# A change to a kernel

A Trainium2 kernel in Tile for eight cores. Each change is traced through the code before it is run; then its result is given, and at the end why.

## The inputs

From the reference program:

~~~python
kernel_name = 'mk_adaln_d1_jaxref_r8_2129ae'
~~~

The reference program's inputs, by name, type and shape, before any split over the cores:

~~~text
L0_attn_x: bfloat16 [32, 256, 128]
L0_attn_conv_w: bfloat16 [4, 1, 128]
L0_attn_conv_b: bfloat16 [128]
L0_attn_Wp: bfloat16 [128, 128]
L0_attn_bp: bfloat16 [128]
L0_attn_Ws: bfloat16 [128, 64]
L0_attn_bs: bfloat16 [64]
L0_attn_A_log: bfloat16 [64]
L0_attn_dt_log: bfloat16 [64]
L0_attn_Wo: bfloat16 [64, 128]
L0_attn_bo: bfloat16 [128]
L0_ffn_Wr: bfloat16 [128, 64]
L0_ffn_br: bfloat16 [64]
L0_ffn_Wup: bfloat16 [64, 128, 32]
L0_ffn_bup: bfloat16 [64, 32]
L0_ffn_Wgate: bfloat16 [64, 128, 32]
L0_ffn_bgate: bfloat16 [64, 32]
L0_ffn_Wdown: bfloat16 [64, 32, 128]
L0_ffn_bdown: bfloat16 [64, 128]
L0_c: bfloat16 [32, 128]
L0_wmod: bfloat16 [128, 768]
~~~

## The kernel

This version passes the check below.

~~~python
from contextlib import ExitStack
import numpy as np
import concourse.bass as bass
from concourse import mybir
F32 = mybir.dt.float32
BF = mybir.dt.bfloat16
I32 = mybir.dt.int32
AF = mybir.ActivationFunctionType
OP = mybir.AluOpType
AX = mybir.AxisListType
ET = mybir.EngineType
GRID = [-2.2, -1.5, -0.8, -0.5, -0.2, -0.13, -0.075, -0.048,
        -0.015, 0.019, 0.063, 0.2, 0.3, 0.46, 1.0, 1.9]
K = len(GRID)
KV, KP = 8, 2
GROUPS = [list(range(8))]
LNEXP = "natural_log_exp_and_others"
SILU = "silu_and_others"
def input_shard_spec():
    eight = ("core_a", "core_b", "hbm")
    return {"L0_attn_x": (eight, None, None), "L0_c": (eight, None)}
def kernel(tc, ins, outs):
    nc = tc.nc
    V, S, G, T = nc.vector, nc.scalar, nc.gpsimd, nc.tensor
    out = outs[0]
    x = ins["L0_attn_x"]
    with tc.sbuf_pool(name="w", bufs=1) as wp, tc.sbuf_pool(name="rot", bufs=3) as rot, \
            ExitStack() as stack, tc.tile_pool(name="dr", bufs=1, space=bass.MemoryType.DRAM) as dr, \
            tc.manual_schedule(engines={ET.PE, ET.Activation, ET.DVE, ET.Pool, ET.SP}):
        def sb(name, shape, dt=F32):
            return wp.tile(shape, dt, name=name)
        psa = tc.psum_pool(name="psa", bufs=1)
        pools = [psa.__enter__()]
        def bank(name, n=512, dt=F32, tag="a", bufs=7):
            return pools[0].tile([128, n], dt, name=name, tag=tag, bufs=bufs)
        def big(name):
            return pools[1].tile([128, 2, 512], F32, name=name, tag="big", bufs=3)
        def small(name, n=512, dt=F32):
            return pools[1].tile([128, n], dt, name=name, tag="sm", bufs=2) if len(pools) > 1 else bank(name, n, dt)
        def row(name):
            return ins[name].rearrange("(o n) -> o n", o=1)
        class Gather:
            def __init__(self, dst):
                self.dst = dst
                self.ctx = tc.collective(replica_groups=GROUPS, shared_outs=[dst], sems=1)
                self.cc = self.ctx.__enter__()
                self.n = 0
            def send(self, dst, src):
                self.cc.remote_dma_broadcast_einops(dst, src, remote_sem=self.cc.sems[0], repeat="R p f -> S p R f")
                self.n += 16
            def wait(self):
                self.cc.wait_inc(self.cc.sems[0], self.n, acquire=[self.dst])
                self.ctx.__exit__(None, None, None)
        S.preload_act_table_set(LNEXP)
        y, a, g = nc.sync, nc.scalar, nc.gpsimd
        rowsA = sb("rowsA", [16, 128], BF)
        V.memset(rowsA[:], 0.0)
        epst = sb("epst", [128, 1])
        V.memset(epst[:], 1e-5)
        xs = sb("xs", [128, 4, 2, 128], BF)
        rowsB = sb("rowsB", [32, 128], BF)
        rowsC = sb("rowsC", [4, 128], BF)
        wmod = sb("wmod", [128, 768], BF)
        wpj = sb("wpj", [128, 2, 64], BF)
        ws = sb("ws", [128, 64], BF)
        wo2 = sb("wo2", [128, 128], BF)
        wr = sb("wr", [128, 64], BF)
        br1 = sb("br1", [1, 64], BF)
        bob = sb("bob", [1, 128], BF)
        bdn = sb("bdn", [128, 128], BF)
        wup = sb("wup", [128, 16, 4, 32], BF)
        wgt = sb("wgt", [128, 16, 4, 32], BF)
        wdn = sb("wdn", [128, 16, 128], BF)
        a.dma_start(out=rowsC[:], in_=ins["L0_c"][:, :])
        for half, eng in ((0, y), (1, a)):
            eng.dma_start(out=xs[:, 2 * half:2 * half + 2].rearrange("p b j d -> p b (j d)"),
                          in_=x[2 * half:2 * half + 2].rearrange("b (p j) d -> p b (j d)", j=2))
        y.dma_start(out=wmod[:], in_=ins["L0_wmod"][:, :])
        y.dma_start(out=rowsA[0:4, :], in_=ins["L0_attn_conv_w"].rearrange("k o d -> (k o) d"))
        a.dma_start(out=rowsA[4:5, :], in_=row("L0_attn_conv_b"))
        y.dma_start(out=rowsA[5:7, 0:64], in_=ins["L0_attn_bp"].rearrange("(c n) -> c n", c=2))
        a.dma_start(out=rowsA[7:8, 0:64], in_=row("L0_attn_bs"))
        y.dma_start(out=rowsA[8:9, 0:64], in_=row("L0_attn_A_log"))
        a.dma_start(out=rowsA[9:10, 0:64], in_=row("L0_attn_dt_log"))
        y.dma_start(out=wpj[:], in_=ins["L0_attn_Wp"].rearrange("d (c n) -> d c n", c=2))
        y.dma_start(out=ws[:], in_=ins["L0_attn_Ws"][:, :])
        y.dma_start(out=wo2[0:64, :], in_=ins["L0_attn_Wo"][:, :])
        y.dma_start(out=wo2[64:128, :], in_=ins["L0_attn_Wo"][:, :])
        y.dma_start(out=bob[:], in_=row("L0_attn_bo"))
        y.dma_start(out=br1[:], in_=row("L0_ffn_br"))
        y.dma_start(out=wr[:], in_=ins["L0_ffn_Wr"][:, :])
        y.dma_start(out=rowsB[0:16, :].rearrange("g (e h) -> g e h", e=4), in_=ins["L0_ffn_bup"].rearrange("(e g) h -> g e h", e=4))
        y.dma_start(out=rowsB[16:32, :].rearrange("g (e h) -> g e h", e=4), in_=ins["L0_ffn_bgate"].rearrange("(e g) h -> g e h", e=4))
        for e in range(4):
            sl = slice(e * 16, e * 16 + 16)
            y.dma_start(out=wup[:, :, e, :], in_=ins["L0_ffn_Wup"][sl].rearrange("g d h -> d g h"))
            y.dma_start(out=wgt[:, :, e, :], in_=ins["L0_ffn_Wgate"][sl].rearrange("g d h -> d g h"))
        for e in range(4):
            y.dma_start(out=wdn[e * 32:e * 32 + 32], in_=ins["L0_ffn_Wdown"][e * 16:e * 16 + 16].rearrange("g h d -> h g d"))
        for h in range(2):
            y.dma_start(out=bdn[h * 64:h * 64 + 64, :], in_=ins["L0_ffn_bdown"][:, :])
        iot = sb("iot", [128, 128], I32)
        G.iota(iot[:], [[1, 128]], base=128, channel_multiplier=-1)
        ones1 = sb("ones1", [1, 512], BF)
        G.memset(ones1[:], 1.0)
        warm = sb("warm", [128, 512], BF)
        G.memset(warm[:], 0.0)
        hT = sb("hT", [128, 4, 260], BF)
        G.memset(hT[:, :, 0:3], 0.0)
        addc = sb("addc", [128, 24])
        G.memset(addc[:], 0.0)
        G.memset(addc[:, 4:8], 1.0)
        G.memset(addc[:, 12:16], 1.0)
        onesf = sb("onesf", [128, 128])
        G.memset(onesf[:], 1.0)
        identb = sb("identb", [128, 128], BF)
        V.tensor_scalar(identb[:], iot[:], 128.0, None, OP.is_equal)
        m64 = sb("m64", [128, 128], I32)
        V.tensor_single_scalar(m64[:], iot[:], 63, OP.bitwise_and)
        hsum = sb("hsum", [128, 128], F32)
        V.tensor_scalar(hsum[:], m64[:], 0.0, None, OP.is_equal)
        identf = sb("identf", [128, 128], F32)
        V.tensor_scalar(identf[:], iot[:], 128.0, None, OP.is_equal)
        def ln_stats(mv, st, src):
            for i in range(4):
                V.bn_stats(st[:, i, :], src(i))
            for i in range(4):
                V.bn_aggr(mv[:, i, :], st[:, i, :])
        def ln_rs(rs, mv):
            S.activation(rs[:], mv[:, :, 1], AF.Ln, bias=epst[:, 0:1])
            S.activation(rs[:], rs[:], AF.Exp, scale=-0.5)
        def ln_nm(nm, mv, rs):
            V.scalar_tensor_tensor(nm[:], mv[:, :, 0], -1.0, rs[:], OP.mult, OP.mult)
        L = {}
        for n in ("a0", "a1", "b0", "b1"):
            L[n] = (sb("mv" + n, [128, 4, 2]), sb("st" + n, [128, 4, 6]), sb("rs" + n, [128, 4]), sb("nm" + n, [128, 4]))
        wps = bank("wps", tag="heat", bufs=1)
        def heat(n):
            for i in range(n):
                T.matmul(wps[:], lhsT=warm[:, 0:128], rhs=warm[:], start=True, stop=True)
        def bn(mv, st, src):
            for i in range(4):
                V.bn_stats(st[:, i, :], src(i))
        def aggr(mv, st):
            for i in range(4):
                V.bn_aggr(mv[:, i, :], st[:, i, :])
        def srcx(half):
            return lambda i: xs[:, 2 * half + i // 2, i % 2, :]
        (mv0, st0, rs0, nm0), (mv1, st1, rs1, nm1) = L["a0"], L["a1"]
        heat(5)
        cpc = small("cpc", 4, BF)
        T.transpose(cpc[:, 0:4], rowsC[:], identb[0:4, 0:4])
        bn(mv0, st0, srcx(0))
        cT = sb("cT", [128, 4])
        V.tensor_copy(cT[:], cpc[:, 0:4])
        sil = sb("sil", [128, 4])
        S.activation(sil[:], cT[:], AF.Exp, scale=-1.0)
        aggr(mv0, st0)
        ln_rs(rs0, mv0)
        V.tensor_scalar(sil[:], sil[:], 1.0, None, OP.add)
        V.bn_stats(st1[:, 0, :], srcx(1)(0))
        V.reciprocal(sil[:], sil[:])
        V.bn_stats(st1[:, 1, :], srcx(1)(1))
        V.tensor_tensor(sil[:], sil[:], cT[:], OP.mult)
        V.bn_stats(st1[:, 2, :], srcx(1)(2))
        V.bn_stats(st1[:, 3, :], srcx(1)(3))
        aggr(mv1, st1)
        ln_rs(rs1, mv1)
        wmf = sb("wmf", [128, 768])
        G.tensor_copy(wmf[:, 0:256], wmod[:, 0:256])
        S.copy(wmf[:, 256:512], wmod[:, 256:512])
        G.tensor_copy(wmf[:, 512:768], wmod[:, 512:768])
        mps = small("mps", 8)
        mps2 = small("mps2", 16)
        order = (0, 1, 3, 4, 2, 5)
        def modmm(js):
            for j in js:
                q = order[j]
                T.matmul((mps if j < 2 else mps2)[:, 4 * (j if j < 2 else j - 2):4 * (j if j < 2 else j - 2) + 4], lhsT=wmf[:, q * 128:(q + 1) * 128], rhs=sil[:], start=True, stop=True)
        heat(6)
        modmm((0, 1))
        heat(4)
        modc = sb("modc", [128, 24])
        ln_nm(nm0, mv0, rs0)
        xh = sb("xh", [128, 8, 128], BF)
        ptA = [bank(f"ptA{i}", 512, BF) for i in range(2)]
        def norm(eng, dst, src, rs, nm, i):
            if eng is S:
                S.activation(dst, src, AF.Identity, scale=rs[:, i:i + 1], bias=nm[:, i:i + 1])
            else:
                eng.tensor_scalar(dst, src, rs[:, i:i + 1], nm[:, i:i + 1], OP.mult, OP.add)
        for half in range(2):
            mv, st, rs, nm = L[f"a{half}"]
            if half:
                ln_nm(nm1, mv1, rs1)
            for i in range(4):
                s = 4 * half + i
                norm((V, S, V, G)[i], xh[:, s, :], xs[:, s // 2, s % 2, :], rs, nm, i)
        V.tensor_tensor(modc[:, 0:8], mps[:, 0:8], addc[:, 0:8], OP.add)
        cpa = small("cpa", 16, BF)
        T.transpose(cpa[:, 0:16], rowsA[:], identb[0:16, 0:16])
        for half in range(2):
            for i in range(4):
                b = 2 * half + i // 2
                T.transpose(ptA[b % 2][:, (b // 2) * 256 + (i % 2) * 128:(b // 2) * 256 + (i % 2) * 128 + 128],
                            xh[:, 4 * half + i, :], identb[:])
        heat(3)
        cols = sb("cols", [128, 16])
        V.tensor_copy(cols[:], cpa[:, 0:16])
        wpk = sb("wpk", [128, 4, 2, 64], BF)
        cbcol = sb("cbcol", [128, 1], BF)
        for k in (0, 1):
            G.tensor_scalar(wpk[:, k], wpj[:], cols[:, k:k + 1], 0.0, OP.mult, OP.add)
        for b in range(4):
            src = ptA[b % 2][:, (b // 2) * 256:(b // 2) * 256 + 256].rearrange("d (j p) -> d p j", j=2)
            dst = hT[:, b, 3:259].rearrange("d (p j) -> d p j", j=2)
            if b % 2 == 0:
                S.activation(dst, src, AF.Identity, scale=modc[:, 4 + b:5 + b], bias=modc[:, b:b + 1])
            else:
                V.tensor_scalar(dst, src, modc[:, 4 + b:5 + b], modc[:, b:b + 1], OP.mult, OP.add)
            if b == 1:
                for k in (2, 3):
                    V.tensor_scalar(wpk[:, k], wpj[:], cols[:, k:k + 1], None, OP.mult)
                V.tensor_copy(cbcol[:], cols[:, 4:5])
        S.preload_act_table_set("softplus")
        pB = [small("pB"), small("pC")]
        pU = small("pU")
        def proj(dst, w, k0, kn):
            for half in range(2):
                for k in range(kn):
                    T.matmul(dst[half * 64:half * 64 + 64], lhsT=w(k),
                             rhs=hT[:, 2 * half:2 * half + 2, k0 + k:k0 + k + 256],
                             start=(k == 0), stop=(k == kn - 1))
        bps = small("bps", 7)
        T.matmul(bps[:, 0:5], lhsT=hsum[:], rhs=cols[:, 5:10], start=True, stop=True)
        for c in range(2):
            for half in range(2):
                T.matmul(bps[half * 64:half * 64 + 64, 5 + c:6 + c], lhsT=wpj[:, c, :], rhs=cbcol[:], start=True, stop=True)
        proj(pB[0][:], lambda k: wpk[:, k, 0, :], 0, 4)
        modmm((4, 5, 2, 3))
        proj(pU[:], lambda k: ws[:], 3, 1)
        proj(pB[1][:], lambda k: wpk[:, k, 1, :], 0, 4)
        vec = sb("vec", [128, 7])
        V.tensor_copy(vec[:], bps[:, 0:7])
        bcv = sb("bcv", [128, 2])
        V.tensor_tensor(bcv[:], vec[:, 5:7], vec[:, 0:2], OP.add)
        spl = sb("spl", [128, 2])
        S.activation(spl[:], vec[:, 3:5], AF.Softplus)
        dec = sb("dec", [128, 1])
        V.tensor_tensor(dec[:], spl[:, 0:1], spl[:, 1:2], OP.mult)
        V.tensor_scalar(dec[:], dec[:], -1.0, 1.0, OP.mult, OP.add)
        d0 = rot.tile([128, 512], F32, name="d0", tag="tA", bufs=4)
        V.tensor_scalar(d0[:], warm[:], dec[:, 0:1], None, OP.add)
        V.memset(d0[:, 256:257], 0.0)
        V.tensor_tensor(modc[:, 8:24], mps2[:, 0:16], addc[:, 8:24], OP.add)
        gcl = sb("gcl", [128, 8])
        gtm = sb("gtm", [128, 8])
        V.tensor_scalar(gtm[:], modc[:, 16:24], 0.0, 2.0, OP.is_ge, OP.mult)
        V.scalar_tensor_tensor(gcl[:], modc[:, 16:24], -1.0, modc[:, 16:24], OP.mult, OP.max)
        V.tensor_scalar(gcl[:], gcl[:], 0.25, None, OP.max)
        V.scalar_tensor_tensor(gcl[:], gtm[:], -1.0, gcl[:], OP.add, OP.mult)
        dg = sb("dg", [128, 4, 128])
        for b in range(4):
            (G if b < 2 else V).tensor_scalar(dg[:, b, :], identf[:], gcl[:, b:b + 1], 0.0, OP.mult, OP.add)
        gps = small("gps")
        for b in range(4):
            T.matmul(gps[:, b * 128:(b + 1) * 128], lhsT=onesf[:], rhs=dg[:, b, :], start=True, stop=True)
        spB = rot.tile([128, 512], F32, name="spB", tag="tA", bufs=4)
        S.activation(spB[:], pB[0][:], AF.Softplus, bias=bcv[:, 0:1])
        gab = sb("gab", [128, 512])
        S.preload_act_table_set(SILU)
        S.copy(gab[:], gps[:])
        d1 = rot.tile([128, 512], F32, name="d1", tag="tA", bufs=4)
        V.scalar_tensor_tensor(d1[:], pU[:], vec[:, 2:3], spB[:], OP.add, OP.mult)
        stt = rot.tile([128, 512], F32, name="stt", tag="tA", bufs=4)
        V.tensor_tensor_scan(stt[:], d0[:], d1[:], 0.0, OP.mult, OP.add)
        thC = rot.tile([128, 512], F32, name="thC", tag="tA", bufs=4)
        S.activation(thC[:], pB[1][:], AF.Tanh, bias=bcv[:, 1:2])
        S.preload_act_table_set(LNEXP)
        wob = sb("wob", [128, 2, 128], BF)
        for half in range(2):
            hs = slice(half * 64, half * 64 + 64)
            V.scalar_tensor_tensor(wob[hs], wo2[hs, :].unsqueeze(1).to_broadcast([64, 2, 128]), spl[hs, 1:2],
                                   gab[hs, half * 256:half * 256 + 256].rearrange("p (b d) -> p b d", b=2),
                                   OP.mult, OP.mult)
        gbo = sb("gbo", [1, 4, 128], BF)
        G.tensor_tensor(gbo[:], gab[0:1, :].rearrange("p (b d) -> p b d", b=4),
                        bob[:].unsqueeze(1).to_broadcast([1, 4, 128]), OP.mult)
        yT = sb("yT", [128, 512], BF)
        V.tensor_tensor(yT[:], stt[:], thC[:], OP.mult)
        cpb = small("cpb", 32, BF)
        T.transpose(cpb[:, 0:32], rowsB[:], identb[0:32, 0:32])
        bug = sb("bug", [128, 32])
        heat(8)
        pidx = sb("pidx", [128, 1], I32)
        G.iota(pidx[:], [[0, 1]], base=0, channel_multiplier=1)
        jcol = sb("jcol", [128, 1])
        G.tensor_scalar(jcol[:], pidx[:], 64.0, 1.0, OP.is_ge, OP.mult)
        sgn = sb("sgn", [128, 1])
        G.tensor_scalar(sgn[:], jcol[:], 2.0, -1.0, OP.mult, OP.add)
        dcol = sb("dcol", [128, 128])
        G.tensor_scalar(dcol[:], hsum[:], sgn[:, 0:1], 0.0, OP.mult, OP.add)
        eye2 = sb("eye2", [128, 64])
        G.tensor_copy(eye2[:], hsum[:, 0:64])
        hcol = sb("hcol", [128, 2], BF)
        G.memset(hcol[:, 0:1], 1.0)
        G.memset(hcol[:, 1:2], -0.5)
        c256 = sb("c256", [1, 16], BF)
        G.memset(c256[:], 256.0)
        gf = sb("gf", [128, K])
        for i in range(K):
            G.memset(gf[:, i:i + 1], float(np.exp(GRID[i])) / 8.0)
        grid = sb("grid", [128, K + 2])
        G.memset(grid[:, 0:1], 0.0)
        G.memset(grid[:, K + 1:K + 2], 1.0)
        cd = sb("cd", [128, 2 * K + 3])
        G.memset(cd[:, 0:1], 4096.0)
        G.memset(cd[:, K + 1:K + 2], 0.0)
        V.tensor_copy(bug[:], cpb[:, 0:32])
        iota32 = sb("iota32", [128, 32])
        G.iota(iota32[:], [[1, 32]], base=1, channel_multiplier=0, allow_small_or_imprecise_dtypes=True)
        ones64 = sb("ones64", [128, 1], BF)
        G.memset(ones64[:], 1.0)
        pa = [small(f"pa{i}") for i in range(2)]
        x2 = sb("x2", [128, 2, 512])
        for half in range(2):
            hs = slice(half * 64, half * 64 + 64)
            for i in range(4):
                s = 4 * half + i
                b, j = s // 2, s % 2
                o = pa[half][:, i * 128:(i + 1) * 128]
                lhs = yT[hs, (b % 2) * 256:(b % 2) * 256 + 256].rearrange("n (p j) -> n j p", j=2)[:, j, :]
                T.matmul(o, lhsT=ones1[:, 0:128], rhs=gbo[:, b, :], start=True, stop=False)
                T.matmul(o, lhsT=lhs, rhs=wob[hs, b % 2, :], start=False, stop=True)
        xh2 = sb("xh2", [128, 8, 128], BF)
        h2T = sb("h2T", [128, 8, 128], BF)
        ptB, lg = {}, {}
        esb = sb("esb", [128, 4, 2, 64])
        psm = sb("psm", [128, 4, 2, 64])
        mx = sb("mx", [128, 2, 4])
        sme = sb("sme", [128, 2, 4])
        def resid(half):
            V.tensor_tensor(x2[:, half, :], pa[half][:], xs[:, 2 * half:2 * half + 2].rearrange("p b j d -> p (b j d)"), OP.add)
        def src2(half):
            return lambda i: x2[:, half, i * 128:(i + 1) * 128]
        def norm2(half):
            mv, st, rs, nm = L[f"b{half}"]
            ln_nm(nm, mv, rs)
            for bb in range(2):
                ptB[half, bb] = small(f"ptB{half}{bb}", 256, BF)
            for i in range(4):
                s = 4 * half + i
                norm((V, S, G, V)[i], xh2[:, s, :], src2(half)(i), rs, nm, i)
                T.transpose(ptB[half, i // 2][:, (i % 2) * 128:(i % 2) * 128 + 128], xh2[:, s, :], identb[:])
        def mod2(half, bb):
            b = 2 * half + bb
            dst = h2T[:, 2 * b:2 * b + 2, :].rearrange("d j p -> d (j p)")
            src = ptB[half, bb][:]
            if bb == 1:
                S.activation(dst, src, AF.Identity, scale=modc[:, 12 + b:13 + b], bias=modc[:, 8 + b:9 + b])
            else:
                V.tensor_scalar(dst, src, modc[:, 12 + b:13 + b], modc[:, 8 + b:9 + b], OP.mult, OP.add)
        def logits(half):
            lg[half] = small(f"lg{half}", 256)
            for i in range(4):
                s = 4 * half + i
                o = lg[half][:, i * 64:(i + 1) * 64]
                T.matmul(o, lhsT=ones1[:, 0:128], rhs=br1[:], start=True, stop=False)
                T.matmul(o, lhsT=h2T[:, s, :], rhs=wr[:], start=False, stop=True)
        def maxes(half):
            V.tensor_reduce(mx[:, half], lg[half][:].rearrange("p (k e) -> p k e", k=4), AX.X, OP.max)
            V.tensor_scalar(mx[:, half], mx[:, half], -1.0, None, OP.mult)
        def exps(half):
            for i in range(4):
                S.activation(esb[:, i, half, :], lg[half][:, i * 64:(i + 1) * 64], AF.Exp, bias=mx[:, half, i:i + 1],
                             accum_out=sme[:, half, i:i + 1])
        def softmax(half):
            V.reciprocal(sme[:, half], sme[:, half])
            V.tensor_tensor(psm[:, :, half, :], esb[:, :, half, :],
                            sme[:, half].unsqueeze(2).to_broadcast([128, 4, 64]), OP.mult)
        hh = sb("hh", [128, 16, 1024], BF)
        sua = [None] * 16
        h2f = h2T[:].rearrange("d s p -> d (s p)")
        ups, gas = iter(range(16)), iter(range(16))
        def ffmm(name, w, g_):
            p = big(f"{name}{g_}")
            for t in range(2):
                T.matmul(p[:, t], lhsT=w[:, g_].rearrange("d e h -> d (e h)"),
                         rhs=h2f[:, t * 512:(t + 1) * 512], start=True, stop=True)
            return p[:].rearrange("p t n -> p (t n)")
        def up(n=1):
            for g_ in [q for _, q in zip(range(n), ups)]:
                sua[g_] = rot.tile([128, 1024], BF, name=f"su{g_}", tag="su", bufs=10)
                S.activation(sua[g_][:], ffmm("pu", wup, g_), AF.Silu, bias=bug[:, g_:g_ + 1])
        def gv(n=1):
            for g_ in [q for _, q in zip(range(n), gas)]:
                V.scalar_tensor_tensor(hh[:, g_, :], ffmm("pg", wgt, g_), bug[:, 16 + g_:17 + g_], sua[g_][:],
                                       OP.add, OP.mult)
        def ga(eng, n=1):
            for g_ in [q for _, q in zip(range(n), gas)]:
                gt = rot.tile([128, 1024], BF, name="gt")
                S.activation(gt[:], ffmm("pg", wgt, g_), AF.Identity, bias=bug[:, 16 + g_:17 + g_])
                eng.tensor_tensor(hh[:, g_, :], gt[:], sua[g_][:], OP.mult)
        ev1 = sb("ev1", [128, 8, 1])
        ex1 = Gather(ev1[:])
        (mv0, st0, rs0, nm0), (mv1, st1, rs1, nm1) = L["b0"], L["b1"]
        resid(0)
        bn(mv0, st0, src2(0))
        aggr(mv0, st0)
        ln_rs(rs0, mv0)
        resid(1)
        heat(5)
        norm2(0)
        bn(mv1, st1, src2(1))
        mod2(0, 1)
        mod2(0, 0)
        aggr(mv1, st1)
        ln_rs(rs1, mv1)
        logits(0)
        heat(3)
        norm2(1)
        maxes(0)
        exps(0)
        mod2(1, 0)
        mod2(1, 1)
        logits(1)
        softmax(0)
        m8 = sb("m8", [128, 2, 8])
        pz = sb("pz", [128, 64])
        V.max(m8[:, 0, :], psm[:, 0, 0, :])
        V.match_replace(pz[:], m8[:, 0, :], psm[:, 0, 0, :], -1.0)
        maxes(1)
        exps(1)
        V.max(m8[:, 1, :], pz[:])
        q1 = small("q1", 1)
        T.matmul(q1[:], lhsT=onesf[:], rhs=m8[:, 1, 7:8], start=True, stop=True)
        vl = sb("vl", [128, 1])
        V.tensor_scalar(vl[:], q1[:], 1.0 / 128.0, None, OP.mult)
        ex1.send(ev1[:], vl[:])
        ex1.wait()
        S.preload_act_table_set(SILU)
        softmax(1)
        psa.__exit__(None, None, None)
        pools.append(stack.enter_context(tc.psum_pool(name="psb", bufs=2, reuse_waits="tile")))
        vb = sb("vb", [128, 1])
        V.tensor_reduce(vb[:], ev1[:].rearrange("p r f -> p (r f)"), AX.X, OP.add)
        V.tensor_scalar(grid[:, 1:K + 1], gf[:], vb[:, 0:1], 0.9999999, OP.mult, OP.min)
        ev2 = sb("ev2", [128, 8, K])
        ex2 = Gather(ev2[:])
        cl = small("cl", K)
        src = psm[:].rearrange("p k h e -> p (k h e)")
        kinds = [V] * KV + [G] * KP + [S] * (K - KV - KP)
        for i in sorted(range(K), key=lambda i: (0.4 * i if kinds[i] is V else 1.4 * (i - KV + 1) if kinds[i] is G else 0.62 * (i - KV - KP + 1))):
            eng = kinds[i]
            mk = rot.tile([128, 4, 128], BF, name="mk" + ("S" if eng is S else "V"), tag="mk" + ("S" if eng is S else "V"), bufs=6)
            dst = mk[:].rearrange("p k m -> p (k m)")
            if eng is S:
                S.activation(dst, src, AF.Sign, bias=grid[:, i + 1:i + 2], scale=-1.0)
            else:
                eng.tensor_scalar(dst, src, grid[:, i + 1:i + 2], 1.0, OP.is_ge, OP.mult)
            for k in range(4):
                T.matmul(cl[:, i:i + 1], lhsT=mk[:, k, :], rhs=hcol[:, 1:2] if eng is S else hcol[:, 0:1],
                         start=(k == 0), stop=(k == 3 and eng is not S))
            if eng is S:
                T.matmul(cl[:, i:i + 1], lhsT=ones1[:, 0:128], rhs=c256[:, 0:1], start=False, stop=True)
        cls = sb("cls", [128, K])
        V.tensor_copy(cls[:], cl[:])
        ex2.send(ev2[:], cls[:])
        ex2.wait()
        pp = small("pp", 512)
        for k in range(4):
            T.transpose(pp[:, k * 128:(k + 1) * 128], psm[:, k].rearrange("p h e -> p (h e)"), identf[:])
        up(2)
        P = sb("P", [128, 512])
        ptot = sb("ptot", [128, 1])
        V.tensor_scalar(P[:], pp[:], 1.0, None, OP.mult, OP.add, accum_out=ptot[:])
        N1 = K + 1
        dvg = sb("dvg", [128, N1])
        V.tensor_tensor(dvg[:], grid[:, 1:N1 + 1], grid[:, 0:N1], OP.subtract)
        csx = cd[:, 0:K + 2]
        V.tensor_reduce(csx[:, 1:K + 1], ev2[:].rearrange("p r f -> p f r"), AX.X, OP.add)
        V.scalar_tensor_tensor(cd[:, K + 2:2 * K + 3], csx[:, 0:N1], 2.0 ** -11, csx[:, 1:N1 + 1], OP.add, OP.subtract)
        q3 = small("q3", 4 * N1 + 2)
        T.matmul(q3[:, 0:2 * N1 + 1], lhsT=onesf[:], rhs=cd[:], start=True, stop=True)
        T.matmul(q3[:, 2 * N1 + 1:4 * N1 + 2], lhsT=hsum[:], rhs=cd[:], start=True, stop=True)
        ctv, dct = q3[:, 0:N1], q3[:, N1 + 1:2 * N1 + 1]
        cev, dce = q3[:, 2 * N1 + 1:3 * N1 + 1], q3[:, 3 * N1 + 2:4 * N1 + 2]
        ev3 = sb("ev3", [128, 8, 2, 10])
        ex3 = Gather(ev3[:])
        up(2)
        rct = sb("rct", [128, N1])
        V.reciprocal(rct[:], dct)
        ft = sb("ft", [128, N1])
        V.scalar_tensor_tensor(ft[:], ctv, -131072.0, rct[:], OP.add, OP.mult)
        rce = sb("rce", [128, N1])
        V.reciprocal(rce[:], dce)
        V.tensor_scalar(ft[:], ft[:], 0.0, 1.0, OP.max, OP.min)
        cv = sb("cv", [128, 1])
        V.scalar_tensor_tensor(ft[:], ft[:], 1.0, dce, OP.mult, OP.mult, accum_out=cv[:])
        k0 = sb("k0", [128, 1])
        V.tensor_scalar(k0[:], cv[:], -1.0 / 64.0, 127.5 + 8388608.0, OP.mult, OP.add)
        V.tensor_scalar(k0[:], k0[:], 8388608.0, 64.0, OP.subtract, OP.mult)
        ca = sb("ca", [128, N1])
        V.tensor_scalar(ca[:], cev, k0[:, 0:1], None, OP.subtract)
        fu = sb("fu", [128, 2, N1])
        V.scalar_tensor_tensor(fu[:, 0, :], ca[:], 16.0, rce[:], OP.add, OP.mult)
        V.scalar_tensor_tensor(fu[:, 1, :], ca[:], -48.0, rce[:], OP.add, OP.mult)
        V.tensor_scalar(fu[:], fu[:], 0.0, 1.0, OP.max, OP.min)
        u2 = sb("u2", [128, 2])
        for j in range(2):
            V.scalar_tensor_tensor(fu[:, j, :], fu[:, j, :], 1.0, dvg[:], OP.mult, OP.mult, accum_out=u2[:, j:j + 1])
        q5 = small("q5", 1)
        T.matmul(q5[:], lhsT=onesf[:], rhs=k0[:], start=True, stop=True)
        ls = sb("ls", [128, 2, 10])
        for j in range(2):
            mk = rot.tile([128, 512], F32, name="mk", bufs=2)
            V.scalar_tensor_tensor(mk[:], P[:], u2[:, j:j + 1], P[:], OP.is_lt, OP.mult, accum_out=ls[:, j, 9:10])
            V.max(ls[:, j, 0:8], mk[:])
            scr = rot.tile([128, 512], BF, name="scrA", bufs=2)
            S.activation(scr[:], P[:], AF.Sign, bias=u2[:, j:j + 1], scale=-1.0, accum_out=ls[:, j, 8:9])
            V.tensor_tensor(ls[:, j, 9:10], ptot[:], ls[:, j, 9:10], OP.subtract)
        for j in range(2):
            for h in range(2):
                ex3.send(ev3[j * 64:j * 64 + 64, :, h, :], ls[h * 64:h * 64 + 64, j, :])
        ex3.wait()
        sumF = sb("sumF", [128, 1])
        V.tensor_scalar(sumF[:], q5[:], 1.0 / 128.0, None, OP.mult)
        kj = sb("kj", [128, 1])
        V.scalar_tensor_tensor(kj[:], jcol[:], 64.0, k0[:], OP.mult, OP.add)
        gv(1)
        ga(G, 2)
        up(1)
        ga(G, 1)
        up(2)
        ev3f = ev3[:].rearrange("p r h f -> p (r h) f")
        srt = sb("srt", [128, 32])
        cand = sb("cand", [128, 16, 8])
        V.max(srt[:, 0:8], ev3f[:, :, 0:8])
        V.match_replace(cand[:], srt[:, 0:8], ev3f[:, :, 0:8], -1.0)
        agg = sb("agg", [128, 2])
        V.tensor_reduce(agg[:], ev3f[:, :, 8:10].rearrange("p a f -> p f a"), AX.X, OP.add)
        V.max(srt[:, 8:16], cand[:])
        cu = sb("cu", [128, 1])
        V.tensor_scalar(cu[:], agg[:, 0:1], -0.5, 4096.0, OP.mult, OP.add)
        V.match_replace(cand[:], srt[:, 8:16], cand[:], -1.0)
        rr = sb("rr", [128, 1])
        V.tensor_tensor(rr[:], kj[:], cu[:], OP.subtract)
        spre = agg[:, 1:2]
        V.max(srt[:, 16:24], cand[:])
        V.tensor_scalar(rr[:], rr[:], 0.0, 32.0, OP.max, OP.min)
        dpre = sb("dpre", [128, 64])
        V.tensor_scalar(dpre[:], dcol[:, 0:64], spre, None, OP.mult)
        V.match_replace(cand[:], srt[:, 16:24], cand[:], -1.0)
        rz = sb("rz", [128, 1])
        V.tensor_scalar(rz[:], rr[:], 0.5, 2.0, OP.is_lt, OP.mult)
        V.max(srt[:, 24:32], cand[:])
        junk = sb("junk", [128, 32])
        sl32 = sb("sl32", [128, 1])
        V.scalar_tensor_tensor(junk[:], iota32[:], rr[:, 0:1], srt[:], OP.is_le, OP.mult, accum_out=sl32[:])
        junk2 = sb("junk2", [128, 32])
        tht = sb("tht", [128, 1])
        V.scalar_tensor_tensor(junk2[:], iota32[:], rr[:, 0:1], srt[:], OP.is_equal, OP.mult, accum_out=tht[:])
        sd = sb("sd", [128, 64])
        V.scalar_tensor_tensor(sd[:], dcol[:, 0:64], sl32[:, 0:1], dpre[:], OP.mult, OP.add)
        q6 = small("q6", 64)
        T.matmul(q6[:], lhsT=onesf[:], rhs=sd[:], start=True, stop=True)
        V.scalar_tensor_tensor(tht[:], tht[:], 1.0 - 2.0 ** -22, rz[:], OP.mult, OP.add)
        th2 = sb("th2", [128, 2])
        V.tensor_tensor(th2[:, 1:2], tht[:], jcol[:], OP.mult)
        V.tensor_tensor(th2[:, 0:1], tht[:], th2[:, 1:2], OP.subtract)
        q7 = small("q7", 2)
        T.matmul(q7[:], lhsT=hsum[:], rhs=th2[:], start=True, stop=True)
        up(1)
        gj = sb("gj", [128, 64])
        ng = sb("ng", [128, 1])
        gcol = sb("gcol", [128, 1])
        V.scalar_tensor_tensor(gj[:], q6[:], 1.0, eye2[:], OP.mult, OP.mult, accum_out=gcol[:])
        V.tensor_scalar(gj[:], q6[:], gcol[:, 0:1], None, OP.is_gt, OP.add, accum_out=ng[:])
        tq = sb("tq", [128, 2])
        V.tensor_copy(tq[:], q7[:, 0:2])
        V.tensor_tensor(tq[:, 1:2], tq[:, 1:2], tq[:, 0:1], OP.subtract)
        se = sb("se", [128, 1])
        V.tensor_scalar(se[:], ng[:], sumF[:, 0:1], 2048.0, OP.add, OP.is_lt)
        th = sb("th", [128, 1])
        V.scalar_tensor_tensor(th[:], se[:], tq[:, 1:2], tq[:, 0:1], OP.mult, OP.add)
        fsT = sb("fsT", [128, 512], BF)
        V.scalar_tensor_tensor(fsT[:], P[:], th[:, 0:1], P[:], OP.is_ge, OP.mult)
        fsd = [dr.tile([64, 512], BF, name=f"fsd{h}") for h in range(2)]
        fxa = sb("fxa", [128, 2, 16, 512], BF)
        for h in range(2):
            (y, a)[h].dma_start(out=fsd[h][:], in_=fsT[h * 64:h * 64 + 64, :])
        for h in range(2):
            for q in range(4):
                sl = slice(4 * q, 4 * q + 4)
                y.dma_start(out=fxa[:, h, sl, :],
                            in_=fsd[h][:].rearrange("(e g) t -> e g t", e=4)[:, sl].rearrange("e g t -> e (g t)")
                            .unsqueeze(1).to_broadcast([4, 32, 2048]))
        for i in range(8):
            up(1)
            gv(1)
            if i % 3 == 1:
                ga(G, 1)
        gv(16)
        rinv = sb("rinv", [128, 8])
        for h in range(2):
            hs = slice(h * 64, h * 64 + 64)
            rsp = small(f"rsp{h}", 4)
            for k in range(4):
                T.matmul(rsp[:, k:k + 1], lhsT=fsT[hs, k * 128:k * 128 + 128], rhs=ones64[hs, :], start=True, stop=True)
            V.tensor_scalar(rinv[:, 4 * h:4 * h + 4], rsp[:, 0:4], 1e-6, None, OP.add)
        V.reciprocal(rinv[:], rinv[:])
        full = sb("full", [128, 2, 8, 512], BF)
        for h in range(2):
            hs = slice(h * 64, h * 64 + 64)
            exo = Gather(full[:, h])
            acc = small(f"acc{h}")
            T.matmul(acc[:], lhsT=bdn[hs, :], rhs=fsT[hs, :], start=True, stop=False)
            for q in range(8):
                hm = rot.tile([128, 2, 512], BF, name="hm", bufs=5)
                eng = G if q == 4 else V
                eng.tensor_tensor(hm[:], hh[:, 2 * q:2 * q + 2, h * 512:(h + 1) * 512], fxa[:, h, 2 * q:2 * q + 2, :], OP.mult)
                for t in range(2):
                    T.matmul(acc[:], lhsT=wdn[:, 2 * q + t, :], rhs=hm[:, t], start=False, stop=(q == 7 and t == 1))
            yb = sb(f"yb{h}", [128, 512], BF)
            for bb in range(2):
                b = 2 * h + bb
                S.activation(yb[:, bb * 256:bb * 256 + 256], acc[:, bb * 256:bb * 256 + 256], AF.Identity, scale=gcl[:, 4 + b:5 + b])
            pt = small(f"pt{h}", 512, BF)
            ob = sb(f"ob{h}", [128, 512], BF)
            for k in range(4):
                ks = slice(k * 128, (k + 1) * 128)
                T.transpose(pt[:, ks], yb[:, ks], identb[:])
            for k in range(4):
                ks = slice(k * 128, (k + 1) * 128)
                V.scalar_tensor_tensor(ob[:, ks], pt[:, ks], rinv[:, 4 * h + k:4 * h + k + 1], x2[:, h, ks], OP.mult, OP.add)
            exo.send(full[:, h], ob[:])
            exo.wait()
            ov = out.rearrange("(r b) (p j) d -> p r b (j d)", b=4, j=2)
            for bb in range(2):
                (y, a)[bb].dma_start(out=ov[:, :, 2 * h + bb], in_=full[:, h, :, bb * 256:bb * 256 + 256])
~~~

## The check

Each version is built for the chip and then run in the instruction-level simulator with its race detector on. The run must end, and the outputs must be finite and agree with the reference within bounds. A version can fail by a data race, a semaphore race, a deadlock, NaN or inf, wrong values, a read of memory that it has not written, or a refusal by the build. The simulator fills memory that was never written with NaN and refuses most reads of bytes that still belong to an earlier tile. Tile gives a tile its slot at its first write; tiles of one tag take their slots in the order in which the code first writes them, while other ready work may be reordered; a deadlock over slots is found when the kernel is built.

## Change 1, to the kernel above

~~~diff
--- before.py
+++ after.py
@@ -12,7 +12,7 @@
 GRID = [-2.2, -1.5, -0.8, -0.5, -0.2, -0.13, -0.075, -0.048,
         -0.015, 0.019, 0.063, 0.2, 0.3, 0.46, 1.0, 1.9]
 K = len(GRID)
-KV, KP = 8, 2
+KV, KP = 9, 1
 GROUPS = [list(range(8))]
 LNEXP = "natural_log_exp_and_others"
 SILU = "silu_and_others"
@@ -381,26 +381,33 @@
         hh = sb("hh", [128, 16, 1024], BF)
         sua = [None] * 16
         h2f = h2T[:].rearrange("d s p -> d (s p)")
-        ups, gas = iter(range(16)), iter(range(16))
+        uq, gq, un, gn = [], [], iter(range(16)), iter(range(16))
         def ffmm(name, w, g_):
             p = big(f"{name}{g_}")
             for t in range(2):
                 T.matmul(p[:, t], lhsT=w[:, g_].rearrange("d e h -> d (e h)"),
                          rhs=h2f[:, t * 512:(t + 1) * 512], start=True, stop=True)
             return p[:].rearrange("p t n -> p (t n)")
-        def up(n=1):
-            for g_ in [q for _, q in zip(range(n), ups)]:
-                sua[g_] = rot.tile([128, 1024], BF, name=f"su{g_}", tag="su", bufs=10)
-                S.activation(sua[g_][:], ffmm("pu", wup, g_), AF.Silu, bias=bug[:, g_:g_ + 1])
-        def gv(n=1):
-            for g_ in [q for _, q in zip(range(n), gas)]:
-                V.scalar_tensor_tensor(hh[:, g_, :], ffmm("pg", wgt, g_), bug[:, 16 + g_:17 + g_], sua[g_][:],
-                                       OP.add, OP.mult)
-        def ga(eng, n=1):
-            for g_ in [q for _, q in zip(range(n), gas)]:
-                gt = rot.tile([128, 1024], BF, name="gt")
-                S.activation(gt[:], ffmm("pg", wgt, g_), AF.Identity, bias=bug[:, 16 + g_:17 + g_])
-                eng.tensor_tensor(hh[:, g_, :], gt[:], sua[g_][:], OP.mult)
+        def ffn(steps):
+            for c in steps.replace(" ", ""):
+                if c == "u":
+                    g_ = next(un)
+                    uq.append((g_, ffmm("pu", wup, g_)))
+                elif c == "g":
+                    g_ = next(gn)
+                    gq.append((g_, ffmm("pg", wgt, g_)))
+                elif c == "s":
+                    g_, p = uq.pop(0)
+                    sua[g_] = rot.tile([128, 1024], BF, name=f"su{g_}", tag="su", bufs=10)
+                    S.activation(sua[g_][:], p, AF.Silu, bias=bug[:, g_:g_ + 1])
+                else:
+                    g_, p = gq.pop(0)
+                    if c == "V":
+                        V.scalar_tensor_tensor(hh[:, g_, :], p, bug[:, 16 + g_:17 + g_], sua[g_][:], OP.add, OP.mult)
+                    else:
+                        gt = rot.tile([128, 1024], BF, name="gt")
+                        S.activation(gt[:], p, AF.Identity, bias=bug[:, 16 + g_:17 + g_])
+                        (G if c == "P" else V).tensor_tensor(hh[:, g_, :], gt[:], sua[g_][:], OP.mult)
         ev1 = sb("ev1", [128, 8, 1])
         ex1 = Gather(ev1[:])
         (mv0, st0, rs0, nm0), (mv1, st1, rs1, nm1) = L["b0"], L["b1"]
@@ -447,7 +454,8 @@
         V.tensor_scalar(grid[:, 1:K + 1], gf[:], vb[:, 0:1], 0.9999999, OP.mult, OP.min)
         ev2 = sb("ev2", [128, 8, K])
         ex2 = Gather(ev2[:])
-        cl = small("cl", K)
+        ffn("uug")
+        cl = small("cl")
         src = psm[:].rearrange("p k h e -> p (k h e)")
         kinds = [V] * KV + [G] * KP + [S] * (K - KV - KP)
         for i in sorted(range(K), key=lambda i: (0.4 * i if kinds[i] is V else 1.4 * (i - KV + 1) if kinds[i] is G else 0.62 * (i - KV - KP + 1))):
@@ -458,25 +466,27 @@
                 S.activation(dst, src, AF.Sign, bias=grid[:, i + 1:i + 2], scale=-1.0)
             else:
                 eng.tensor_scalar(dst, src, grid[:, i + 1:i + 2], 1.0, OP.is_ge, OP.mult)
+            T.matmul(cl[:, 256:512], lhsT=warm[:, 0:128], rhs=warm[:, 0:256], start=True, stop=True)
             for k in range(4):
                 T.matmul(cl[:, i:i + 1], lhsT=mk[:, k, :], rhs=hcol[:, 1:2] if eng is S else hcol[:, 0:1],
                          start=(k == 0), stop=(k == 3 and eng is not S))
             if eng is S:
                 T.matmul(cl[:, i:i + 1], lhsT=ones1[:, 0:128], rhs=c256[:, 0:1], start=False, stop=True)
         cls = sb("cls", [128, K])
-        V.tensor_copy(cls[:], cl[:])
+        V.tensor_copy(cls[:], cl[:, 0:K])
         ex2.send(ev2[:], cls[:])
         ex2.wait()
         pp = small("pp", 512)
         for k in range(4):
             T.transpose(pp[:, k * 128:(k + 1) * 128], psm[:, k].rearrange("p h e -> p (h e)"), identf[:])
-        up(2)
+        ffn("susu")
         P = sb("P", [128, 512])
         ptot = sb("ptot", [128, 1])
         V.tensor_scalar(P[:], pp[:], 1.0, None, OP.mult, OP.add, accum_out=ptot[:])
         N1 = K + 1
         dvg = sb("dvg", [128, N1])
         V.tensor_tensor(dvg[:], grid[:, 1:N1 + 1], grid[:, 0:N1], OP.subtract)
+        ffn("Vg")
         csx = cd[:, 0:K + 2]
         V.tensor_reduce(csx[:, 1:K + 1], ev2[:].rearrange("p r f -> p f r"), AX.X, OP.add)
         V.scalar_tensor_tensor(cd[:, K + 2:2 * K + 3], csx[:, 0:N1], 2.0 ** -11, csx[:, 1:N1 + 1], OP.add, OP.subtract)
@@ -487,7 +497,7 @@
         cev, dce = q3[:, 2 * N1 + 1:3 * N1 + 1], q3[:, 3 * N1 + 2:4 * N1 + 2]
         ev3 = sb("ev3", [128, 8, 2, 10])
         ex3 = Gather(ev3[:])
-        up(2)
+        ffn("susuPg")
         rct = sb("rct", [128, N1])
         V.reciprocal(rct[:], dct)
         ft = sb("ft", [128, N1])
@@ -527,11 +537,7 @@
         V.tensor_scalar(sumF[:], q5[:], 1.0 / 128.0, None, OP.mult)
         kj = sb("kj", [128, 1])
         V.scalar_tensor_tensor(kj[:], jcol[:], 64.0, k0[:], OP.mult, OP.add)
-        gv(1)
-        ga(G, 2)
-        up(1)
-        ga(G, 1)
-        up(2)
+        ffn("suVgsuPg")
         ev3f = ev3[:].rearrange("p r h f -> p (r h) f")
         srt = sb("srt", [128, 32])
         cand = sb("cand", [128, 16, 8])
@@ -570,7 +576,7 @@
         V.tensor_tensor(th2[:, 0:1], tht[:], th2[:, 1:2], OP.subtract)
         q7 = small("q7", 2)
         T.matmul(q7[:], lhsT=hsum[:], rhs=th2[:], start=True, stop=True)
-        up(1)
+        ffn("suPg")
         gj = sb("gj", [128, 64])
         ng = sb("ng", [128, 1])
         gcol = sb("gcol", [128, 1])
@@ -595,32 +601,35 @@
                 y.dma_start(out=fxa[:, h, sl, :],
                             in_=fsd[h][:].rearrange("(e g) t -> e g t", e=4)[:, sl].rearrange("e g t -> e (g t)")
                             .unsqueeze(1).to_broadcast([4, 32, 2048]))
-        for i in range(8):
-            up(1)
-            gv(1)
-            if i % 3 == 1:
-                ga(G, 1)
-        gv(16)
         rinv = sb("rinv", [128, 8])
-        for h in range(2):
+        full = sb("full", [128, 2, 8, 512], BF)
+        accs, late = {}, []
+        ov = out.rearrange("(r b) (p j) d -> p r b (j d)", b=4, j=2)
+        def flush():
+            while late:
+                late.pop(0)()
+        def hm(h, q, eng=V):
+            hs = slice(h * 64, h * 64 + 64)
+            if q == 0:
+                accs[h] = small(f"acc{h}")
+            acc = accs[h]
+            m = rot.tile([128, 2, 512], BF, name="hm", bufs=5)
+            eng.tensor_tensor(m[:], hh[:, 2 * q:2 * q + 2, h * 512:(h + 1) * 512], fxa[:, h, 2 * q:2 * q + 2, :], OP.mult)
+            flush()
+            def mm():
+                if q == 0:
+                    T.matmul(acc[:], lhsT=bdn[hs, :], rhs=fsT[hs, :], start=True, stop=False)
+                for t in range(2):
+                    T.matmul(acc[:], lhsT=wdn[:, 2 * q + t, :], rhs=m[:, t], start=False, stop=(q == 7 and t == 1))
+            late.append(mm)
+        def rows(h):
             hs = slice(h * 64, h * 64 + 64)
             rsp = small(f"rsp{h}", 4)
             for k in range(4):
                 T.matmul(rsp[:, k:k + 1], lhsT=fsT[hs, k * 128:k * 128 + 128], rhs=ones64[hs, :], start=True, stop=True)
             V.tensor_scalar(rinv[:, 4 * h:4 * h + 4], rsp[:, 0:4], 1e-6, None, OP.add)
-        V.reciprocal(rinv[:], rinv[:])
-        full = sb("full", [128, 2, 8, 512], BF)
-        for h in range(2):
-            hs = slice(h * 64, h * 64 + 64)
-            exo = Gather(full[:, h])
-            acc = small(f"acc{h}")
-            T.matmul(acc[:], lhsT=bdn[hs, :], rhs=fsT[hs, :], start=True, stop=False)
-            for q in range(8):
-                hm = rot.tile([128, 2, 512], BF, name="hm", bufs=5)
-                eng = G if q == 4 else V
-                eng.tensor_tensor(hm[:], hh[:, 2 * q:2 * q + 2, h * 512:(h + 1) * 512], fxa[:, h, 2 * q:2 * q + 2, :], OP.mult)
-                for t in range(2):
-                    T.matmul(acc[:], lhsT=wdn[:, 2 * q + t, :], rhs=hm[:, t], start=False, stop=(q == 7 and t == 1))
+        def finish(h):
+            acc = accs[h]
             yb = sb(f"yb{h}", [128, 512], BF)
             for bb in range(2):
                 b = 2 * h + bb
@@ -633,8 +642,36 @@
             for k in range(4):
                 ks = slice(k * 128, (k + 1) * 128)
                 V.scalar_tensor_tensor(ob[:, ks], pt[:, ks], rinv[:, 4 * h + k:4 * h + k + 1], x2[:, h, ks], OP.mult, OP.add)
+            exo = Gather(full[:, h])
             exo.send(full[:, h], ob[:])
             exo.wait()
-            ov = out.rearrange("(r b) (p j) d -> p r b (j d)", b=4, j=2)
             for bb in range(2):
                 (y, a)[bb].dma_start(out=ov[:, :, 2 * h + bb], in_=full[:, h, :, bb * 256:bb * 256 + 256])
+        rows(0)
+        rows(1)
+        V.reciprocal(rinv[:], rinv[:])
+        ffn("suVgsuPgsuVgsuVg")
+        ffn("suPg")
+        hm(0, 0)
+        ffn("suVg")
+        hm(0, 1)
+        ffn("sDg")
+        hm(0, 2)
+        ffn("sPg")
+        hm(0, 3)
+        ffn("Vg")
+        hm(0, 4)
+        ffn("D")
+        hm(0, 5)
+        hm(0, 6)
+        hm(0, 7)
+        flush()
+        hm(1, 0)
+        hm(1, 1)
+        hm(1, 2, G)
+        hm(1, 3)
+        finish(0)
+        for q in range(4, 8):
+            hm(1, q)
+        flush()
+        finish(1)
~~~

### Trace

1. The hunks in order.
 - `KV, KP = 9, 1`: engine split of the 16 count masks; tags mkV and mkS.
 - `up`/`gv`/`ga` become `ffn(steps)`: lists `uq`, `gq`, iterators `un`, `gn`; PSUM tag "big" (3 slots of two banks), SBUF tags su (10) and gt, tile `hh`.
 - `ffn("uug")` goes before `cl`, which grows to a 512-column bank.
 - A filler matmul is added into `cl[:, 256:512]`; the copy is narrowed to `cl[:, 0:K]`.
 - `ffn("susu")`, `"Vg"`, `"susuPg"`, `"suVgsuPg"` and `"suPg"` replace the old calls.
 - The tail becomes `hm`, `rows`, `finish` and `flush`: tag sm (2 slots), tag hm (5), `rinv`, `full`; `Gather` opens after `ob`.

2. Mask split. `kinds = [V] * KV + [G] * KP + [S] * (K - KV - KP)` gives 9 + 1 + 6 = 16. The Pool mask is i = 9, with key 1.4 * (9 - 9 + 1) = 1.4. The ACT masks are i = 10 to 15, with keys from 0.62 * (10 - 10 + 1) = 0.62. Every i appears once. ACT masks still get `hcol[:, 1:2]` and the `c256` correction, so each column keeps its meaning. Pool reads `psm` and `grid` and writes `mk`, all in SBUF, which is legal for it.

3. Does the filler spoil the counts? For each i, `T.matmul(cl[:, 256:512], ..., start=True, stop=True)` comes before the four matmuls on column i. The Trainium skill's PSUM page says a first matmul clears the written bits of the whole bank over the touched quadrants, not the data. At the second trip, the group of the previous column has received its last matmul: k = 3 for V or Pool, the `c256` one for ACT. The page also says PSUM writes land in issue order. No group is open when the bits are cleared, and finished columns keep their data. Column i's own k = 0 uses start and k = 1 to 3 add; no filler stands between them. `warm` is written by `G.memset(warm[:], 0.0)`. `cls` reads only columns 0 to 15, all written. The filler is harmless.

4. The "big" slots at the first strings. "uug" writes pu0, pu1 and pg0: three tiles, three slots. "susu": s0 reads pu0, u2 may take its slot; s1 reads pu1, u3 follows. "Vg": V consumes pg0 with `sua[0]`, which s0 wrote; g1 follows. "susuPg": s2, u4, s3, u5, P on g1, g2. Each new matmul follows a consumer that has been issued, so outstanding tiles stay at three: u4, u5, g2. Could PE block on a consumer that itself needs a later PE instruction? The consumers here read older PSUM tiles and older `sua`. Even if g3 were given u5's slot, s5 needs only u5 and a su slot, neither of which depends on g3. No cycle shows.

5. The middle strings. "suVgsuPg": s4, u6, V g2, g3, s5, u7, P g3, g4. "suPg": s6, u8, P g4, g5. "suVgsuPgsuVgsuVg": s7, u9, V g5, g6; s8, u10, P g6, g7; s9, u11, V g7, g8; s10, u12, V g8, g9. Each use of `sua[g_]` is preceded by its s: at V g8, s8 has run. su10 reuses the slot of su0, whose reader V g0 was issued much earlier. The su tag holds.

6. The last strings. "suPg": s11, u13, P g9, g10. "suVg": s12, u14, V g10, g11. "sDg": s13, D g11, g12. "sPg": s14, P g12, g13. "Vg": V g13, g14. "D": D g14. Then no further `ffn` call is printed. Does the range reach 15?

7. Count by letter. u: 2 (uug) + 2 (susu) + 2 (susuPg) + 2 (suVgsuPg) + 1 (suPg) + 4 (the long string) + 1 (suPg) + 1 (suVg) = 15, so indices 0 to 14. s: 2 + 2 + 2 + 1 + 4 + 1 + 1 + 1 + 1 = 15. g: 1 + 1 + 1 + 2 + 1 + 4 + 1 + 1 + 1 + 1 + 1 = 15. Consumers V, P, D: 1 + 1 + 2 + 1 + 4 + 1 + 1 + 1 + 1 + 1 + 1 = 15. The lists end empty, so nothing pops from an empty list, but group 15 is never computed. The old calls made 2 + 2 + 1 + 2 + 1 + 8 = 16 ups, and `gv(16)` drained the remaining gates; the new code has no such drain.

8. Who writes `hh[:, 15, :]`? The only writers are the two branches `hh[:, g_, :]` in `ffn`, and g_ stops at 14. `hh = sb("hh", [128, 16, 1024], BF)` comes from pool w with bufs=1, and nothing clears it. The reader is `hm(0, 7)`: `hh[:, 2 * q:2 * q + 2, ...]` with q = 7 is rows 14 and 15, columns 0 to 511. `hm(1, 7)` reads columns 512 to 1023. V therefore multiplies bytes that were never written, holding NaN, into `m`; the matmul with `wdn[:, 15, :]` would carry them into `acc0`. This happens on every schedule.

9. The other tail places. sm order of first writes: rsp0, rsp1, acc0, acc1, pt0, pt1. The `mm` of (0, 0) is issued in the flush of `hm(0, 1)`, after both rsp. acc1 is first written in the flush of `hm(1, 1)`, while acc0 holds the other slot; pt0 needs acc0's release, given by the two `yb` activations that need only acc0. It does not wait on acc1. `flush()` after `hm(0, 7)` issues the stop matmul before `finish(0)`. The closure `mm` binds `m`, `q` and `acc` per call of `hm`, so it takes the right tile. The hm tag has five slots and at most one deferred matmul pair, so it holds. `rinv` is fully written by `rows(0)` and `rows(1)` before the reciprocal.

10. `exo = Gather(full[:, h])` now opens after `ob`, and its send and wait stay paired at 16. What the entry itself synchronises is not printed.

11. Weighing. The slot and PSUM changes hold as traced. The certain fault is the missing sixteenth FFN group: `hm(0, 7)` reads `hh[:, 15, 0:512]`, which no instruction writes. The forecast is a read of never-written memory at that multiply; the alternative name for the same event is the NaN filling those bytes, which would show as a non-finite value.

Verdict before the run: it reads memory that it has not written, or goes out of bounds (chance of passing: 3 in 100).

### Result

The version read memory that it had not written, or went out of bounds.

~~~text
concourse.bass_interp.WorkerFailure: Worker process crashed during simulation: 1 (exit code 1), 2 (exit code 1), 3 (exit code 1), 4 (exit code 1), 5 (exit code 1), 6 (exit code 1), 7 (exit code 1), 8 (exit code 1)
Worker 1 raised RuntimeError: Attempt to read data for sbuf tensor hh_450 (id: 92) accessed memory that's partially uninitialized
(The other workers' errors are in this exception's `raised`, and on stderr.)
~~~

## Trying a fix

Steps 7 and 8 found this fault: the partially uninitialized tensor `hh_450` in worker 1's message is `hh`, whose row 15 `hm(0, 7)` reads. A repair must add one `u`, `s`, `g` and consumer before `hm(0, 7)`; the last strings have free "big" slots for them.

~~~diff
--- before.py
+++ after.py
@@ -656,11 +656,11 @@
         ffn("suVg")
         hm(0, 1)
-        ffn("sDg")
+        ffn("suDg")
         hm(0, 2)
         ffn("sPg")
         hm(0, 3)
-        ffn("Vg")
+        ffn("sVg")
         hm(0, 4)
-        ffn("D")
+        ffn("DgV")
         hm(0, 5)
         hm(0, 6)
~~~

Each letter class now counts 16, so both halves of `hh[:, 15, :]` are written before `hm(0, 7)`. Outstanding "big" tiles never exceed three: u14, u15, g12, then fewer. `su15` takes the slot of `su5`, whose reader ran in the long string. No space is added. The remaining risk is a fault the crash hid, in the later-opened output `Gather` or the interleaved `acc0` and `acc1`; both traced clean as far as printed. Chance of passing: 86 in 100.

The patched version passed the check.

The pass confirms that the sixteenth group was the only fault this check meets in the changed version; the patched version was not run on a chip. The patch cures it: `hh[:, 15, :]` receives its real product, and the change's interleaving stays. It gives up no part of the change and adds no wait beyond those of the added work. No second place needs mending. The three edited strings were not run apart.

## Why change 1 failed

The rule comes from the check's text: a version can fail by a read of memory that it has not written. Before the change, 16 calls' worth of `up` and the closing `gv(16)` protected row 15, since the drain took every gate that was left. A chip would be harmed too (not run): by the code, whatever bytes lie in row 15 go through `wdn[:, 15, :]` into both accumulators in place of the group's product.

The trace in hindsight. The forecast was right. Steps 7 and 8 decided it, and both hold: the letters recount to 15 in each class, and `hm(0, 7)` is the first reader of row 15.

Step 10 left open what entering `Gather` synchronises, since those lines are not printed. The patched version keeps that order and passes, so the simulator has no complaint there, nor about the filler matmul or the sm slots. Step 11 offered NaN as an alternative name; the message settles it as a refused read.

To carry over. When loops over a fixed number of groups are replaced by hand-written step strings, count each letter over all strings against the number of groups the reader consumes, above all when a final draining call is removed.
